# A change to a kernel

A Trainium2 kernel in Tile for eight cores. Each change is traced through the code before it is run; then its result is given, and at the end why.

## The inputs

From the reference program:

~~~python
kernel_name = 'mk_macaron_d1_jaxref_r4_582f08'
~~~

The reference program's inputs, by name, type and shape, before any split over the cores:

~~~text
L0_attn_query: bfloat16 [8, 1024, 256]
L0_attn_Wq: bfloat16 [256, 1024]
L0_attn_Wk: bfloat16 [256, 1024]
L0_attn_Wv: bfloat16 [256, 1024]
L0_attn_Wo: bfloat16 [1024, 256]
L0_attn_span_val: bfloat16 [1, 16, 1, 1]
L0_ffn_w_gate: bfloat16 [704, 256]
L0_ffn_w_up: bfloat16 [704, 256]
L0_ffn_w_down: bfloat16 [256, 704]
~~~

## The kernel

This version passes the check below.

~~~python
from concourse import bass, mybir
from concourse.masks import make_identity
DT = mybir.dt
BF, F32, F16, I16, I32 = DT.bfloat16, DT.float32, DT.float16, DT.int16, DT.int32
A = mybir.AluOpType
AF = mybir.ActivationFunctionType
PSUM = bass.MemoryType.PSUM
NT = 8
D = 256
FF = 704
H = 16
ROUND_C = 1.5 * 2.0**32
SUB = 2.0**14
def input_shard_spec():
    allm = ("core_a", "core_b", "hbm")
    return {
        "L0_attn_query": (allm, None, None),
        "L0_ffn_w_down": (allm, None),
    }
class K:
    def __init__(self, tc, ins, outs):
        self.tc, self.nc, self.ins, self.out = tc, tc.nc, ins, outs[0]
    def newton_rstd(self, var, n, eps):
        nc, sm = self.nc, self.small
        v = sm.tile([128, n], F32, name="nv")
        nc.gpsimd.tensor_scalar(out=v[:], in0=var, scalar1=eps, scalar2=None, op0=A.add)
        y = sm.tile([128, n], F32, name="ny")
        nc.gpsimd.tensor_tensor(out=y[:], in0=v[:], in1=self.mhalf[:, 0:n], op=A.pow)
        return y
    def ln_stats(self, src, tiles, need_bias):
        nc, sm = self.nc, self.small
        n = len(tiles)
        st = sm.tile([128, n, 6], F32, name="st")
        mv = sm.tile([128, n, 2], F32, name="mv")
        for i, t in enumerate(tiles):
            nc.vector.bn_stats(out=st[:, i, :], in_=src[:, t, :])
            nc.vector.bn_aggr(out=mv[:, i, :], in_=st[:, i, :])
        rs = self.newton_rstd(mv[:, :, 1], n, 1e-5)
        nb = None
        if need_bias:
            nm = sm.tile([128, n], F32, name="nm")
            nc.gpsimd.tensor_scalar(out=nm[:], in0=mv[:, :, 0], scalar1=-1.0, scalar2=None, op0=A.mult)
            nb = sm.tile([128, n], F32, name="nb")
            nc.gpsimd.tensor_tensor(out=nb[:], in0=nm[:], in1=rs[:], op=A.mult)
        return mv, rs, nb
    def quant(self, src, T, B, floor, tag):
        nc, qp = self.nc, self.qp
        n = 16 * B
        m = qp.tile([128, T, n], BF, name="m_" + tag)
        nc.vector.tensor_scalar(out=m[:].bitcast(I16), in0=src.bitcast(I16), scalar1=0x7FFF, scalar2=None,
                                op0=A.bitwise_and)
        w = 8 * B
        while w >= B:
            nc.vector.tensor_tensor(out=m[:, :, 0:w], in0=m[:, :, 0:w], in1=m[:, :, w : 2 * w], op=A.max)
            w //= 2
        sc = qp.tile([128, T, B], BF, name="sc_" + tag)
        nc.vector.tensor_scalar(out=sc[:], in0=m[:, :, 0:B], scalar1=SUB / 6.0, scalar2=SUB * floor,
                                op0=A.mult, op1=A.max)
        inv = qp.tile([128, T, B], BF, name="inv_" + tag)
        with nc.allow_low_precision("block scale kept in bf16"):
            nc.vector.reciprocal(out=inv[:], in_=sc[:])
        xn = qp.tile([128, T, n], F16, name="xn_" + tag)
        def bc(t):
            return t[:].unsqueeze(2).broadcast_to([128, T, 16, B])
        def v4(t):
            return t.rearrange("p t (j b) -> p t j b", b=B)
        nc.vector.tensor_tensor(out=v4(xn[:]), in0=v4(src), in1=bc(inv), op=A.mult)
        nc.vector.tensor_scalar(out=xn[:].bitcast(I16), in0=xn[:].bitcast(I16), scalar1=ROUND_C, scalar2=ROUND_C,
                                op0=A.add, op1=A.subtract)
        q = qp.tile([128, T, n], BF, name="q_" + tag)
        nc.vector.tensor_tensor(out=v4(q[:]), in0=v4(xn[:]), in1=bc(sc), op=A.mult)
        return q
    def quant_weight(self, src, P, T, out_view, M):
        nc, wp = self.nc, self.wprep
        m = wp.tile([128, T], F32, name="wm")
        nc.vector.tensor_reduce(out=m[0:P, :], in_=src, axis=mybir.AxisListType.X, op=A.max, apply_absolute_value=True)
        sc = wp.tile([128, T], F32, name="wsc")
        nc.vector.tensor_scalar(out=sc[0:P, :], in0=m[0:P, :], scalar1=SUB / 6.0, scalar2=SUB * 1e-12,
                                op0=A.mult, op1=A.max)
        inv = wp.tile([128, T], F32, name="winv")
        nc.vector.reciprocal(out=inv[0:P, :], in_=sc[0:P, :])
        xn = wp.tile([128, T, 16], F16, name="wxn")
        nc.vector.tensor_tensor(out=xn[0:P], in0=src, in1=inv[0:P, :].unsqueeze(2).broadcast_to([P, T, 16]), op=A.mult)
        nc.vector.tensor_scalar(out=xn[0:P].bitcast(I16), in0=xn[0:P].bitcast(I16), scalar1=ROUND_C,
                                scalar2=ROUND_C, op0=A.add, op1=A.subtract)
        nc.vector.tensor_tensor(
            out=out_view, in0=xn[0:P].rearrange("p (m b) j -> p m b j", m=M),
            in1=sc[0:P, :].rearrange("p (m b) -> p m b", m=M).unsqueeze(3).broadcast_to([P, M, T // M, 16]), op=A.mult)
    def wtile(self, shape, dt, name):
        return self.pf.tile(shape, dt, name=name, tag="f")
    def prep_weights(self):
        nc, tc, ins = self.nc, self.tc, self.ins
        pid = nc.sync.partition_id()
        gu = self.wprep.tile([128, 2, D], BF, name="gu")
        for m, key in enumerate(("L0_ffn_w_gate", "L0_ffn_w_up")):
            v = ins[key][:, :].rearrange("(b j) k -> j b k", j=16)
            for j2 in range(2):
                nc.sync.dma_start(out=gu[j2 * 44 : (j2 + 1) * 44, m, :],
                                  in_=v[bass.ds(pid * 2 + j2, 1), :, :].squeeze(0))
        x0 = self.x0
        qv = ins["L0_attn_query"][0].rearrange("(t p) d -> p t d", p=128)
        nc.scalar.dma_start(out=x0[:, 0:2, :], in_=qv[:, 0:2, :])
        wd = self.wprep.tile([32, FF], BF, name="wd")
        nc.scalar.dma_start(out=wd[:], in_=ins["L0_ffn_w_down"][:, :])
        self.span = self.const.tile([128, H], BF, name="span")
        nc.scalar.dma_start(out=self.span[:], in_=ins["L0_attn_span_val"][:, :, 0, 0].broadcast_to([128, H]))
        nc.scalar.dma_start(out=x0[:, 2:8, :], in_=qv[:, 2:8, :])
        guq = self.wprep.tile([128, 2, D], BF, name="guq")
        self.quant_weight(gu[0:88].rearrange("p m (b j) -> p (m b) j", j=16), 88, 32,
                          guq[0:88].rearrange("p m (j b) -> p m b j", j=16), 2)
        send1 = self.wprep.tile([128, 2, 2, 88], BF, name="send1")
        pt = self.wtile([128, 2, 2, 88], BF, "pt1")
        for m in range(2):
            for c in range(2):
                nc.tensor.transpose(pt[:, m, c, :], guq[0:88, m, 128 * c : 128 * c + 128], self.ident[0:88, 0:88])
        nc.vector.tensor_copy(out=send1[:], in_=pt[:])
        yield
        wdq = self.wprep.tile([32, FF], BF, name="wdq")
        self.quant_weight(wd[:].rearrange("p (b j) -> p b j", j=16), 32, 44,
                          wdq[:].rearrange("p (m j b) -> p m b j", j=16, m=1), 1)
        send2 = self.wprep.tile([128, 6, 32], BF, name="send2")
        pt2 = self.wtile([128, 6, 32], BF, "pt2")
        for c in range(6):
            lo = 128 * c if c < 5 else FF - 128
            nc.tensor.transpose(pt2[:, c, :], wdq[:, lo : lo + 128], self.ident[0:32, 0:32])
        nc.vector.tensor_copy(out=send2[:], in_=pt2[:])
        nc.vector.memset(send2[0:64, 5, :], 0.0)
        with tc.collective(replica_groups=[list(range(8))], shared_outs=[self.wgu[:], self.wdn[:]], sems=2) as cc:
            n1 = cc.remote_dma_broadcast_einops(self.wgu[:], send1[:].rearrange("p a b c -> p (a b c)"),
                                                remote_sem=cc.sems[0], repeat="R p f -> S p R f")
            n2 = cc.remote_dma_broadcast_einops(self.wdn[:], send2[:].rearrange("p a b -> p (a b)"),
                                                remote_sem=cc.sems[1], repeat="R p f -> S p R f")
            cc.wait_inc(cc.sems[0], n1, acquire=[self.wgu[:]])
            cc.wait_inc(cc.sems[1], n2, acquire=[self.wdn[:]])
    def load_weights(self):
        nc, ins = self.nc, self.ins
        wgu = self.wgu[:].rearrange("p r (m c n) -> p r m c n", m=2, c=2)
        for c in range(2):
            for m in range(2):
                nc.gpsimd.tensor_copy(out=self.wc[:, c, m, :].rearrange("p (r n) -> p r n", r=8), in_=wgu[:, :, m, c, :])
        for i, key in enumerate(("L0_attn_Wq", "L0_attn_Wk", "L0_attn_Wv")):
            nc.sync.dma_start(out=self.wqkv[:, i, :, :], in_=ins[key][:, :].rearrange("(c p) n -> p c n", p=128))
        nc.scalar.dma_start(out=self.wo[:], in_=ins["L0_attn_Wo"][:, :].rearrange("(c p) n -> p c n", p=128))
    def prep_mask(self):
        nc = self.nc
        span = self.span
        io = self.const.tile([128, NT], F32, name="io")
        nc.gpsimd.iota(io[:], pattern=[[128, NT]], base=0, channel_multiplier=1, allow_small_or_imprecise_dtypes=True)
        sp32 = self.const.tile([128, H], F32, name="sp32")
        nc.gpsimd.tensor_scalar(out=sp32[:], in0=span[:], scalar1=1024.0, scalar2=None, op0=A.mult)
        mk = self.mask
        nc.vector.tensor_tensor(out=mk[:], in0=sp32[:].unsqueeze(1).broadcast_to([128, NT, H]),
                                in1=io[:].unsqueeze(2).broadcast_to([128, NT, H]), op=A.add)
        nc.vector.tensor_scalar(out=mk[:], in0=mk[:], scalar1=1.0 / 33.0, scalar2=0.0, op0=A.mult, op1=A.max)
        nc.vector.tensor_scalar(out=mk[:], in0=mk[:], scalar1=1.0, scalar2=None, op0=A.min)
        nc.vector.tensor_scalar(out=self.vp[:, :, :, 64], in0=mk[:], scalar1=1e-8, scalar2=None, op0=A.add)
    def normalise(self, src, t, out, mv, rs, nb, i, act):
        nc = self.nc
        in0 = src[:, t, :]
        if len(out.shape) == 3:
            in0 = in0.rearrange("p (b j) -> p b j", j=16)
        if act:
            nc.scalar.activation(out=out, in_=in0, func=AF.Identity, scale=rs[:, i : i + 1], bias=nb[:, i : i + 1])
        else:
            nc.vector.tensor_scalar(out=out, in0=in0, scalar1=mv[:, i, 0:1], scalar2=rs[:, i : i + 1],
                                    op0=A.subtract, op1=A.mult)
    def ffn_x(self, src, tiles, act):
        nc = self.nc
        n = len(tiles)
        mv, rs, nb = self.ln_stats(src, tiles, act)
        xh = self.qp.tile([128, 2, D], BF, name="xh")
        for i, t in enumerate(tiles):
            self.normalise(src, t, xh[:, i, :].rearrange("p (j b) -> p b j", j=16), mv, rs, nb, i, act)
        xq = self.quant(xh[:, 0:n, :], n, 16, 1e-12, "x")
        xqT = self.act.tile([128, 2, 2, 128], BF, name="xqT", bufs=4)
        pt = self.pf.tile([128, 2, 2, 128], BF, name="ptx", tag="f")
        for i in range(n):
            for c in range(2):
                nc.tensor.transpose(pt[:, c, i, :], xq[:, i, 128 * c : 128 * c + 128], self.ident[:])
        self.copy(xqT[:, :, 0:n, :], pt[:, :, 0:n, :], act)
        self.xqT[tiles[0]] = xqT
        yield
    def copy(self, out, in_, act):
        if act:
            self.nc.scalar.copy(out=out, in_=in_)
        else:
            self.nc.vector.tensor_copy(out=out, in_=in_)
    def ffn_gu1(self, tiles):
        nc = self.nc
        xqT = self.xqT[tiles[0]]
        wgu = self.wgu[:].rearrange("p r (m c n) -> p r m c n", m=2, c=2)
        hh = self.qp.tile([128, 2, FF], BF, name="hh")
        self.hh[tiles[0]] = hh
        for i in range(2):
            for hf in range(2):
                pw = self.ps.tile([128, 2, 512], F32, name="gpw", tag="s")
                for m in range(2):
                    for c in range(2):
                        nc.tensor.matmul(pw[:, m, 0:352], lhsT=xqT[:, c, i, :],
                                         rhs=wgu[:, 4 * hf : 4 * hf + 4, m, c, :], start=(c == 0), stop=(c == 1))
                s = self.qp.tile([128, 352], BF, name="sg")
                nc.scalar.activation(out=s[:], in_=pw[:, 0, 0:352], func=AF.Silu)
                nc.vector.tensor_tensor(out=hh[:, i, 352 * hf : 352 * hf + 352], in0=s[:], in1=pw[:, 1, 0:352], op=A.mult)
                yield
    def ffn_gu2(self, tiles, wide=False):
        nc = self.nc
        xqT = self.xqT[tiles[0]]
        hh = self.qp.tile([128, 2, FF], BF, name="hh")
        self.hh[tiles[0]] = hh
        for i in range(len(tiles)):
            for k, (lo, w) in enumerate(((0, 256), (256, 256), (512, 192))):
                if wide and k % 2:
                    ps = self.ps.tile([128, 2, 512], F32, name="gpw", tag="s")[:, 0, :]
                else:
                    ps = self.pf.tile([128, 512], F32, name="gps", tag="f")[:]
                ps = ps.rearrange("p (m n) -> p m n", m=2)[:, :, 0:w]
                for c in range(2):
                    nc.tensor.matmul(ps, lhsT=xqT[:, c, i, :], rhs=self.wc[:, c, :, lo : lo + w],
                                     start=(c == 0), stop=(c == 1))
                th = self.qp.tile([128, 352], BF, name="th")
                nc.scalar.activation(out=th[:, 0:w], in_=ps[:, 0, :], func=AF.Tanh, scale=0.5)
                s = self.qp.tile([128, 352], BF, name="sg")
                nc.vector.scalar_tensor_tensor(out=s[:, 0:w], in0=th[:, 0:w], scalar=1.0, in1=ps[:, 0, :],
                                               op0=A.add, op1=A.mult)
                nc.vector.tensor_tensor(out=hh[:, i, lo : lo + w], in0=s[:, 0:w], in1=ps[:, 1, :], op=A.mult)
                yield
    def ffn_dn(self, tiles, finish, floor, split, act):
        nc = self.nc
        hh = self.hh[tiles[0]]
        n = len(tiles)
        wdn = self.wdn[:].rearrange("p r (c n) -> p r c n", c=6)
        if not split:
            hq = self.quant(hh[:, 0:n, :], n, 44, floor, "h")
        for i in range(n):
            if split:
                hqi = self.quant(hh[:, i : i + 1, :], 1, 44, floor, "h")[:, 0, :]
            else:
                hqi = hq[:, i, :]
            pt = self.pf.tile([128, 6, 128], BF, name="pth", tag="f")
            for c in range(6):
                lo = 128 * c if c < 5 else FF - 128
                nc.tensor.transpose(pt[:, c, :], hqi[:, lo : lo + 128], self.ident[:])
            hT = self.act.tile([128, 6, 128], BF, name="hT")
            self.copy(hT[:], pt[:], act)
            dps = self.pf.tile([128, 512], F32, name="dps", tag="f")
            for c in range(6):
                nc.tensor.matmul(dps[:, 0:D], lhsT=hT[:, c, :], rhs=wdn[:, :, c, :], start=(c == 0), stop=(c == 5))
            finish(tiles[i], dps[:, 0:D])
            yield
    def qkv(self, tiles):
        nc = self.nc
        t0 = tiles[0]
        mv, rs, nb = self.ln_stats(self.x1, tiles, True)
        xl = self.qp.tile([128, 2, D], BF, name="xl")
        for i, t in enumerate(tiles):
            self.normalise(self.x1, t, xl[:, i, :], mv, rs, nb, i, True)
        pool, tag = self.po, "o"
        pt = pool.tile([128, 2, 2, 128], BF, name="ptl", tag=tag)
        for i in range(2):
            for c in range(2):
                nc.tensor.transpose(pt[:, c, i, :], xl[:, i, 128 * c : 128 * c + 128], self.ident[:])
        xT = self.act.tile([128, 2, 2, 128], BF, name="xT")
        self.copy(xT[:], pt[:], True)
        yield
        for g in range(4):
            ps = self.ps.tile([128, 2, 2, 256], F32, name="qps", tag="s")
            for k in range(2):
                for m in range(2):
                    for c in range(2):
                        nc.tensor.matmul(ps[:, k, m, :],
                                         lhsT=self.wqkv[:, m, c, 128 * (2 * g + k) : 128 * (2 * g + k) + 128],
                                         rhs=xT[:, c, :, :], start=(c == 0), stop=(c == 1))
            nc.scalar.copy(out=self.qk[:, 2 * g : 2 * g + 2, :, 128 * t0 : 128 * t0 + 256], in_=ps[:])
            i, hf = divmod(g, 2)
            t = tiles[i]
            ps = pool.tile([128, 512], F32, name="vps", tag=tag)
            for c in range(2):
                nc.tensor.matmul(ps[:], lhsT=xT[:, c, i, :], rhs=self.wqkv[:, 2, c, 512 * hf : 512 * hf + 512],
                                 start=(c == 0), stop=(c == 1))
            nc.vector.tensor_tensor(out=self.vp[:, t, 8 * hf : 8 * hf + 8, 0:64],
                                    in0=ps[:].rearrange("p (h d) -> p h d", d=64),
                                    in1=self.mask[:, t, 8 * hf : 8 * hf + 8].unsqueeze(2).broadcast_to([128, 8, 64]),
                                    op=A.mult)
            yield
    def scores(self, tiles, chunks, hp):
        nc = self.nc
        t0, n = tiles[0], len(tiles)
        q0, q1 = 128 * t0, 128 * t0 + 128 * n
        P = self.pp.tile([128, 4, 2, 512], BF, name="P")
        for ci, (w, parts) in enumerate(chunks):
            sp = self.ps.tile([128, 2, 512], F32, name="sps", tag="s")
            for kt, off, lo in parts:
                for a in range(2):
                    r = slice(64 * a, 64 * a + 64)
                    nc.tensor.matmul(sp[:, a, off : off + 128 * n - lo],
                                     lhsT=self.qk[r, hp, 1, 128 * kt : 128 * kt + 128],
                                     rhs=self.qk[r, hp, 0, q0 + lo : q1], start=True, stop=True)
            nc.scalar.activation(out=P[:, ci, :, 0:w], in_=sp[:, :, 0:w], func=AF.Exp, scale=1.0 / 64)
            for kt, off, lo in parts:
                if kt >= t0:
                    dg = P[:, ci, :, off : off + 128]
                    nc.gpsimd.affine_select(out=dg, in_=dg, pattern=[[0, 2], [1, 128]], compare_op=A.is_ge,
                                            fill=0.0, base=0, channel_multiplier=-1)
        return P
    def attn(self, tiles):
        nc = self.nc
        t0, n = tiles[0], len(tiles)
        chunks, parts, off = [], [], 0
        for kt in range(tiles[-1] + 1):
            lo = max(0, 128 * (kt - t0))
            if off + 128 * n - lo > 512:
                chunks.append((off, parts))
                parts, off = [], 0
            parts.append((kt, off, lo))
            off += 128 * n - lo
        chunks.append((off, parts))
        where = {kt: (ci, off, lo) for ci, (_, parts) in enumerate(chunks) for kt, off, lo in parts}
        ot = self.act.tile([128, 8, 2, 128], BF, name="ot")
        Ps = {0: self.scores(tiles, chunks, 0)}
        for hp in range(8):
            if hp < 7:
                Ps[hp + 1] = self.scores(tiles, chunks, hp + 1)
            P = Ps.pop(hp)
            o = self.po.tile([128, 512], F32, name="ops", tag="o")
            for a in range(2):
                for i, t in enumerate(tiles):
                    for kt in range(t + 1):
                        ci, off, lo = where[kt]
                        off += 128 * i - lo
                        nc.tensor.matmul(o[:, 130 * a + 65 * i : 130 * a + 65 * i + 65],
                                         lhsT=P[:, ci, a, off : off + 128],
                                         rhs=self.vp[:, kt, 2 * hp + a, :], start=(kt == 0), stop=(kt == t))
            ov = o[:, 0:260].rearrange("p (a i d) -> p a i d", a=2, i=2)[:, :, 0:n, :]
            rec = self.small.tile([128, 2, 2], F32, name="rec")
            nc.vector.reciprocal(out=rec[:, :, 0:n], in_=ov[:, :, :, 64])
            on = self.qp.tile([128, 2, 2, 64], BF, name="on")
            nc.vector.tensor_tensor(out=on[:, 0:n].rearrange("p i a d -> p a i d"), in0=ov[:, :, :, 0:64],
                                    in1=rec[:, :, 0:n].unsqueeze(3).broadcast_to([128, 2, n, 64]), op=A.mult)
            pt = o[:, 264:392].bitcast(BF).rearrange("p (i q) -> p i q", i=2)
            for i in range(n):
                nc.tensor.transpose(pt[:, i, :], on[:, i, :, :].rearrange("p a d -> p (a d)"), self.ident[:])
            self.copy(ot[:, hp, 0:n, :], pt[:, 0:n, :], False)
            yield
        for i, t in enumerate(tiles):
            ps = self.po.tile([128, 512], F32, name="wops", tag="o")
            for hp in range(8):
                nc.tensor.matmul(ps[:, 0:D], lhsT=ot[:, hp, i, :], rhs=self.wo[:, hp, :], start=(hp == 0), stop=(hp == 7))
            nc.vector.tensor_tensor(out=self.x2[:, t, :], in0=self.x1[:, t, :], in1=ps[:, 0:D], op=A.add)
        yield
    def fin1(self, t, ps):
        self.nc.vector.scalar_tensor_tensor(out=self.x1[:, t, :], in0=ps, scalar=0.5 if t < 4 else 0.25, in1=self.x0[:, t, :],
                                            op0=A.mult, op1=A.add)
    def fin2(self, t, ps):
        self.nc.vector.scalar_tensor_tensor(out=self.xo[:, t, :], in0=ps, scalar=0.25,
                                            in1=self.x2[:, t, :], op0=A.mult, op1=A.add)
    def send(self, tiles):
        nc, tc = self.nc, self.tc
        n = len(tiles)
        every = self.gat.tile([128, 8, n * D], BF, name="every%d" % n)
        with tc.collective(replica_groups=[list(range(8))], shared_outs=[every[:]], sems=1) as cc:
            n1 = cc.remote_dma_broadcast_einops(every[:], self.xo[:, tiles[0] : tiles[0] + n, :].rearrange("p t d -> p (t d)"),
                                                remote_sem=cc.sems[0], repeat="R p f -> S p R f")
            cc.wait_inc(cc.sems[0], n1, acquire=[every[:]])
        for i, t in enumerate(tiles):
            nc.sync.dma_start(out=self.out[:, 128 * t : 128 * t + 128, :].rearrange("r p d -> p r d"),
                              in_=every[:, :, D * i : D * i + D])
    def run(self):
        from contextlib import ExitStack
        tc, nc = self.tc, self.nc
        with ExitStack() as es:
            pool = lambda name, bufs, **k: es.enter_context(tc.tile_pool(name=name, bufs=bufs, **k))
            self.const = pool("const", 1)
            self.wprep = pool("wprep", 1)
            self.small = pool("small", 3)
            self.qp = pool("qp", 2)
            self.act = pool("act", 2)
            self.pp = pool("pp", 3)
            self.ps = pool("ps", 2, space=PSUM)
            self.po = pool("po", 2, space=PSUM)
            self.pf = pool("pf", 2, space=PSUM)
            self.gat = pool("gat", 1)
            c = self.const
            self.ident = c.tile([128, 128], BF, name="ident")
            self.x0 = c.tile([128, NT, D], BF, name="x0")
            self.x1 = c.tile([128, NT, D], F32, name="x1")
            self.x2 = c.tile([128, NT, D], F32, name="x2")
            self.wc = c.tile([128, 2, 2, FF], BF, name="wc")
            self.hh = {}
            self.xo = c.tile([128, NT, D], BF, name="xo")
            self.xqT = {}
            self.wgu = c.tile([128, 8, 352], BF, name="wgu")
            self.wdn = c.tile([128, 8, 192], BF, name="wdn")
            self.wqkv = c.tile([128, 3, 2, 1024], BF, name="wqkv")
            self.wo = c.tile([128, 8, D], BF, name="wo")
            self.mask = c.tile([128, NT, H], F32, name="mask")
            self.vp = c.tile([128, NT, H, 65], BF, name="vp")
            self.qk = c.tile([128, 8, 2, 1024], BF, name="qk")
            make_identity(nc, self.ident[:])
            self.mhalf = c.tile([128, NT], F32, name="mhalf")
            nc.gpsimd.memset(self.mhalf[:], -0.5)
            blocks = [[2 * b, 2 * b + 1] for b in range(4)]
            def drain(*gens):
                for g in gens:
                    for _ in g:
                        pass
            def weave(*gens):
                live = [[g, n, 0] for g, n in gens]
                while live:
                    e = min(live, key=lambda e: e[2] / e[1])
                    e[2] += 1
                    try:
                        next(e[0])
                    except StopIteration:
                        live.remove(e)
            def seq(*gens):
                for g in gens:
                    yield from g
            x1 = lambda b: self.ffn_x(self.x0, blocks[b], True)
            gu1 = lambda b: self.ffn_gu1(blocks[b]) if b < 2 else self.ffn_gu2(blocks[b])
            dn1 = lambda b, split=False: self.ffn_dn(blocks[b], self.fin1, 1e-12 if b < 2 else 2e-12, split, True)
            qkv = lambda b: self.qkv(blocks[b])
            def f2(tiles, last=False):
                yield from self.ffn_x(self.x2, tiles, last)
                yield from self.ffn_gu2(tiles, last)
                yield from self.ffn_dn(tiles, self.fin2, 2e-12, False, last)
                self.send(tiles)
            pw = self.prep_weights()
            next(pw)
            drain(x1(0), pw, x1(1))
            self.load_weights()
            self.prep_mask()
            drain(gu1(0), x1(2), gu1(1), dn1(0, True), x1(3))
            weave((qkv(0), 5), (seq(gu1(2), dn1(1)), 8))
            weave((self.attn([0, 1]), 9), (gu1(3), 6))
            weave((qkv(1), 5), (dn1(2), 2))
            weave((self.attn([2, 3]), 9), (seq(dn1(3), f2([0, 1])), 11))
            drain(qkv(2), qkv(3))
            weave((self.attn([4, 5]), 9), (f2([2, 3]), 9))
            weave((self.attn([6]), 9), (f2([4, 5]), 9))
            weave((self.attn([7]), 9), (f2([6]), 5))
            drain(f2([7], True))
def kernel(tc, ins, outs):
    K(tc, ins, outs).run()
~~~

## The check

Each version is built for the chip and then run in the instruction-level simulator with its race detector on. The run must end, and the outputs must be finite and agree with the reference within bounds. A version can fail by a data race, a semaphore race, a deadlock, NaN or inf, wrong values, a read of memory that it has not written, or a refusal by the build. The simulator fills memory that was never written with NaN and refuses most reads of bytes that still belong to an earlier tile. Tile gives a tile its slot at its first write; tiles of one tag take their slots in the order in which the code first writes them, while other ready work may be reordered; a deadlock over slots is found when the kernel is built.

## Change 1, to the kernel above

~~~diff
--- before.py
+++ after.py
@@ -44,48 +44,65 @@
             nc.gpsimd.tensor_tensor(out=nb[:], in0=nm[:], in1=rs[:], op=A.mult)
         return mv, rs, nb
     def quant(self, src, T, B, floor, tag):
+        q = self.qp.tile([128, T, 16 * B], BF, name="q_" + tag)
+        for _ in self.quant_steps(src, T, B, floor, tag, q[:]):
+            pass
+        return q
+    def quant_steps(self, src, T, B, floor, tag, q):
         nc, qp = self.nc, self.qp
         n = 16 * B
         m = qp.tile([128, T, n], BF, name="m_" + tag)
         nc.vector.tensor_scalar(out=m[:].bitcast(I16), in0=src.bitcast(I16), scalar1=0x7FFF, scalar2=None,
                                 op0=A.bitwise_and)
+        yield
         w = 8 * B
         while w >= B:
             nc.vector.tensor_tensor(out=m[:, :, 0:w], in0=m[:, :, 0:w], in1=m[:, :, w : 2 * w], op=A.max)
             w //= 2
+            yield
         sc = qp.tile([128, T, B], BF, name="sc_" + tag)
         nc.vector.tensor_scalar(out=sc[:], in0=m[:, :, 0:B], scalar1=SUB / 6.0, scalar2=SUB * floor,
                                 op0=A.mult, op1=A.max)
+        yield
         inv = qp.tile([128, T, B], BF, name="inv_" + tag)
         with nc.allow_low_precision("block scale kept in bf16"):
             nc.vector.reciprocal(out=inv[:], in_=sc[:])
+        yield
         xn = qp.tile([128, T, n], F16, name="xn_" + tag)
         def bc(t):
             return t[:].unsqueeze(2).broadcast_to([128, T, 16, B])
         def v4(t):
             return t.rearrange("p t (j b) -> p t j b", b=B)
         nc.vector.tensor_tensor(out=v4(xn[:]), in0=v4(src), in1=bc(inv), op=A.mult)
+        yield
         nc.vector.tensor_scalar(out=xn[:].bitcast(I16), in0=xn[:].bitcast(I16), scalar1=ROUND_C, scalar2=ROUND_C,
                                 op0=A.add, op1=A.subtract)
-        q = qp.tile([128, T, n], BF, name="q_" + tag)
-        nc.vector.tensor_tensor(out=v4(q[:]), in0=v4(xn[:]), in1=bc(sc), op=A.mult)
-        return q
+        yield
+        nc.vector.tensor_tensor(out=v4(q), in0=v4(xn[:]), in1=bc(sc), op=A.mult)
+        yield
     def quant_weight(self, src, P, T, out_view, M):
         nc, wp = self.nc, self.wprep
         m = wp.tile([128, T], F32, name="wm")
         nc.vector.tensor_reduce(out=m[0:P, :], in_=src, axis=mybir.AxisListType.X, op=A.max, apply_absolute_value=True)
+        yield
         sc = wp.tile([128, T], F32, name="wsc")
         nc.vector.tensor_scalar(out=sc[0:P, :], in0=m[0:P, :], scalar1=SUB / 6.0, scalar2=SUB * 1e-12,
                                 op0=A.mult, op1=A.max)
+        yield
         inv = wp.tile([128, T], F32, name="winv")
+        yield
         nc.vector.reciprocal(out=inv[0:P, :], in_=sc[0:P, :])
+        yield
         xn = wp.tile([128, T, 16], F16, name="wxn")
         nc.vector.tensor_tensor(out=xn[0:P], in0=src, in1=inv[0:P, :].unsqueeze(2).broadcast_to([P, T, 16]), op=A.mult)
+        yield
         nc.vector.tensor_scalar(out=xn[0:P].bitcast(I16), in0=xn[0:P].bitcast(I16), scalar1=ROUND_C,
                                 scalar2=ROUND_C, op0=A.add, op1=A.subtract)
+        yield
         nc.vector.tensor_tensor(
             out=out_view, in0=xn[0:P].rearrange("p (m b) j -> p m b j", m=M),
             in1=sc[0:P, :].rearrange("p (m b) -> p m b", m=M).unsqueeze(3).broadcast_to([P, M, T // M, 16]), op=A.mult)
+        yield
     def wtile(self, shape, dt, name):
         return self.pf.tile(shape, dt, name=name, tag="f")
     def prep_weights(self):
@@ -105,42 +122,50 @@
         self.span = self.const.tile([128, H], BF, name="span")
         nc.scalar.dma_start(out=self.span[:], in_=ins["L0_attn_span_val"][:, :, 0, 0].broadcast_to([128, H]))
         nc.scalar.dma_start(out=x0[:, 2:8, :], in_=qv[:, 2:8, :])
+        self.gu, self.wd = gu, wd
+    def prep_gu(self):
+        nc, gu = self.nc, self.gu
         guq = self.wprep.tile([128, 2, D], BF, name="guq")
-        self.quant_weight(gu[0:88].rearrange("p m (b j) -> p (m b) j", j=16), 88, 32,
-                          guq[0:88].rearrange("p m (j b) -> p m b j", j=16), 2)
-        send1 = self.wprep.tile([128, 2, 2, 88], BF, name="send1")
+        yield from self.quant_weight(gu[0:88].rearrange("p m (b j) -> p (m b) j", j=16), 88, 32,
+                                     guq[0:88].rearrange("p m (j b) -> p m b j", j=16), 2)
+        self.send1 = self.wprep.tile([128, 2, 2, 88], BF, name="send1")
         pt = self.wtile([128, 2, 2, 88], BF, "pt1")
         for m in range(2):
             for c in range(2):
                 nc.tensor.transpose(pt[:, m, c, :], guq[0:88, m, 128 * c : 128 * c + 128], self.ident[0:88, 0:88])
-        nc.vector.tensor_copy(out=send1[:], in_=pt[:])
-        yield
+        yield
+        nc.vector.tensor_copy(out=self.send1[:], in_=pt[:])
+        yield
+    def prep_wd(self):
+        nc, wd = self.nc, self.wd
         wdq = self.wprep.tile([32, FF], BF, name="wdq")
-        self.quant_weight(wd[:].rearrange("p (b j) -> p b j", j=16), 32, 44,
-                          wdq[:].rearrange("p (m j b) -> p m b j", j=16, m=1), 1)
-        send2 = self.wprep.tile([128, 6, 32], BF, name="send2")
+        self.send2 = self.wprep.tile([128, 6, 32], BF, name="send2")
+        nc.vector.memset(self.send2[0:64, 5, :], 0.0)
+        yield from self.quant_weight(wd[:].rearrange("p (b j) -> p b j", j=16), 32, 44,
+                                     wdq[:].rearrange("p (m j b) -> p m b j", j=16, m=1), 1)
         pt2 = self.wtile([128, 6, 32], BF, "pt2")
         for c in range(6):
             lo = 128 * c if c < 5 else FF - 128
             nc.tensor.transpose(pt2[:, c, :], wdq[:, lo : lo + 128], self.ident[0:32, 0:32])
-        nc.vector.tensor_copy(out=send2[:], in_=pt2[:])
-        nc.vector.memset(send2[0:64, 5, :], 0.0)
-        with tc.collective(replica_groups=[list(range(8))], shared_outs=[self.wgu[:], self.wdn[:]], sems=2) as cc:
-            n1 = cc.remote_dma_broadcast_einops(self.wgu[:], send1[:].rearrange("p a b c -> p (a b c)"),
-                                                remote_sem=cc.sems[0], repeat="R p f -> S p R f")
-            n2 = cc.remote_dma_broadcast_einops(self.wdn[:], send2[:].rearrange("p a b -> p (a b)"),
-                                                remote_sem=cc.sems[1], repeat="R p f -> S p R f")
-            cc.wait_inc(cc.sems[0], n1, acquire=[self.wgu[:]])
-            cc.wait_inc(cc.sems[1], n2, acquire=[self.wdn[:]])
+        yield
+        nc.vector.tensor_copy(out=self.send2[:, 0:5, :], in_=pt2[:, 0:5, :])
+        nc.vector.tensor_copy(out=self.send2[64:128, 5, :], in_=pt2[64:128, 5, :])
+        yield
+    def exchange(self, dst, src):
+        with self.tc.collective(replica_groups=[list(range(8))], shared_outs=[dst[:]], sems=1) as cc:
+            n = cc.remote_dma_broadcast_einops(dst[:], src, remote_sem=cc.sems[0], repeat="R p f -> S p R f")
+            cc.wait_inc(cc.sems[0], n, acquire=[dst[:]])
     def load_weights(self):
         nc, ins = self.nc, self.ins
+        for i, key in enumerate(("L0_attn_Wq", "L0_attn_Wk", "L0_attn_Wv")):
+            nc.sync.dma_start(out=self.wqkv[:, i, :, :], in_=ins[key][:, :].rearrange("(c p) n -> p c n", p=128))
+        nc.scalar.dma_start(out=self.wo[:], in_=ins["L0_attn_Wo"][:, :].rearrange("(c p) n -> p c n", p=128))
+    def copy_weights(self):
+        nc = self.nc
         wgu = self.wgu[:].rearrange("p r (m c n) -> p r m c n", m=2, c=2)
         for c in range(2):
             for m in range(2):
                 nc.gpsimd.tensor_copy(out=self.wc[:, c, m, :].rearrange("p (r n) -> p r n", r=8), in_=wgu[:, :, m, c, :])
-        for i, key in enumerate(("L0_attn_Wq", "L0_attn_Wk", "L0_attn_Wv")):
-            nc.sync.dma_start(out=self.wqkv[:, i, :, :], in_=ins[key][:, :].rearrange("(c p) n -> p c n", p=128))
-        nc.scalar.dma_start(out=self.wo[:], in_=ins["L0_attn_Wo"][:, :].rearrange("(c p) n -> p c n", p=128))
     def prep_mask(self):
         nc = self.nc
         span = self.span
@@ -164,14 +189,16 @@
         else:
             nc.vector.tensor_scalar(out=out, in0=in0, scalar1=mv[:, i, 0:1], scalar2=rs[:, i : i + 1],
                                     op0=A.subtract, op1=A.mult)
-    def ffn_x(self, src, tiles, act):
+    def ffn_x(self, src, tiles, act, stats=None):
         nc = self.nc
         n = len(tiles)
-        mv, rs, nb = self.ln_stats(src, tiles, act)
+        mv, rs, nb = stats or self.ln_stats(src, tiles, act)
         xh = self.qp.tile([128, 2, D], BF, name="xh")
         for i, t in enumerate(tiles):
             self.normalise(src, t, xh[:, i, :].rearrange("p (j b) -> p b j", j=16), mv, rs, nb, i, act)
-        xq = self.quant(xh[:, 0:n, :], n, 16, 1e-12, "x")
+            yield
+        xq = self.qp.tile([128, 2, 16 * 16], BF, name="q_x")
+        yield from self.quant_steps(xh[:, 0:n, :], n, 16, 1e-12, "x", xq[:, 0:n, :])
         xqT = self.act.tile([128, 2, 2, 128], BF, name="xqT", bufs=4)
         pt = self.pf.tile([128, 2, 2, 128], BF, name="ptx", tag="f")
         for i in range(n):
@@ -424,12 +451,27 @@
                 yield from self.ffn_gu2(tiles, last)
                 yield from self.ffn_dn(tiles, self.fin2, 2e-12, False, last)
                 self.send(tiles)
-            pw = self.prep_weights()
-            next(pw)
-            drain(x1(0), pw, x1(1))
-            self.load_weights()
+            def alternate(*gens):
+                gens = list(gens)
+                while gens:
+                    for g in list(gens):
+                        try:
+                            next(g)
+                        except StopIteration:
+                            gens.remove(g)
+            self.prep_weights()
+            with tc.manual_schedule(engines={mybir.EngineType.DVE}):
+                st = [self.ln_stats(self.x0, blocks[b], b > 0) for b in range(2)]
+                xs = [self.ffn_x(self.x0, blocks[b], b > 0, st[b]) for b in range(2)]
+                alternate(self.prep_gu(), xs[0])
+                self.exchange(self.wgu, self.send1[:].rearrange("p a b c -> p (a b c)"))
+                self.load_weights()
+                alternate(seq(self.prep_wd(), xs[1]), seq(gu1(0)))
+                self.exchange(self.wdn, self.send2[:].rearrange("p a b -> p (a b)"))
+            drain(gu1(1), dn1(0, True))
+            self.copy_weights()
             self.prep_mask()
-            drain(gu1(0), x1(2), gu1(1), dn1(0, True), x1(3))
+            drain(x1(2), x1(3))
             weave((qkv(0), 5), (seq(gu1(2), dn1(1)), 8))
             weave((self.attn([0, 1]), 9), (gu1(3), 6))
             weave((qkv(1), 5), (dn1(2), 2))
~~~

### Trace

1. Hunks in order.
   - `quant` becomes a wrapper that allocates `q_`+tag and drains a new generator `quant_steps`, which takes the output as an AP.
   - `quant_weight` becomes a generator (tags `wm`, `wsc`, `winv`, `wxn`, pool `wprep`, one slot each).
   - `prep_weights` now issues only loads and stores `self.gu`, `self.wd`. `prep_gu` and `prep_wd` are generators (`guq`, `send1`, `pt1`; `wdq`, `send2`, `pt2`).
   - The zeroing of `send2[0:64, 5, :]` moves to the front, and the copy splits in two.
   - One collective with two semaphores becomes two calls of `exchange`, one semaphore each.
   - `load_weights` loses the `wc` copies to `copy_weights`.
   - `ffn_x` takes `stats`, yields inside, and allocates `q_x` as `[128, 2, 256]`.
   - `run` adds `alternate`, a `tc.manual_schedule` block over DVE, and a new order of phases.

2. `quant` and `quant_steps`. For tag "h", B = 44: n = 704, and the `w` loop runs 352, 176, 88, 44, then 22 < 44 ends it. The first max reads columns 0..703, all written by the bitwise_and. The last leaves the maxima in `m[:, :, 0:44]`, which `sc` reads. `v4(q)` now gets `q[:]`, an AP, as `v4(q[:])` did. The wrapper's `for _ in ...: pass` exhausts the generator, so the final multiply is issued before `return q`. `tile()` for `q` comes earlier, but its slot is taken at that multiply, so its place among slots is unchanged.

3. Is any generator called without being iterated? `quant_weight` is called twice, both with `yield from`. `quant_steps` is called in `quant` (looped) and in `ffn_x` (`yield from`). `prep_weights` has no `yield` left, so the plain call executes. `ln_stats`, `exchange`, `load_weights` and `copy_weights` are plain functions. None is dropped.

4. `send2` coverage. It is `[128, 6, 32]`. The memset writes partitions 0..63 of chunk 5; `send2[:, 0:5, :]` writes chunks 0..4 on all partitions; `send2[64:128, 5, :]` writes the rest. Every byte the broadcast reads is written, and the three regions are disjoint. For c = 5, lo = 576, so partitions 0..63 would repeat columns 576..639 already in chunk 4; they are zero as before. `pt2` is fully written by six transposes. The new copy starts at partition 64 on both sides and reads bf16 PSUM into SBUF. The Trainium skill's PSUM page allows VectorE to read any dtype there at element alignment, and chunk 5 starts at byte 320.

5. Statistics. `st[0]` comes from `ln_stats(self.x0, [0, 1], False)`: `nb` is None, and `xs[0]` has `act` False, so `normalise` uses `mv` and `rs` on VectorE and never indexes `nb`. `st[1]` has `act` True and a built `nb`. A nonempty tuple is truthy, so `stats or ...` does not recompute. Both forms compute (x − mean)·rstd, with rounding differences only. `small` has three slots per tag and two sets are alive. The next set, in `x1(2)`, takes a third slot; the set after it waits for readers that stand earlier in code.

6. `alternate(self.prep_gu(), xs[0])`, by hand.
   - Trip 1: the `wm` reduce; tile 0 normalised.
   - Trip 3: `winv` is only named, with nothing issued; `xs[0]` issues its bitwise_and.
   - Trip 8: four transposes into `pt1`. Trip 9: its copy to `send1`.
   - `xs[0]` has 2 + 10 quant yields, so trip 13 issues the `ptx` transposes, the VectorE copy and `self.xqT[0] = xqT`.
   
   The generator lists shrink safely because `for g in list(gens)` walks a copy. `self.send1` exists and is filled before `exchange` traces its read.

7. Could tag "f" (two slots) lock with VectorE in fixed order? First writes run `pt1`, `ptx` of block 0, `pt2`, `ptx` of block 1. `pt2` needs `pt1` released, whose sole reader is the `send1` copy, earlier on VectorE. `ptx` of block 1 needs the first `ptx` released, whose reader is the VectorE copy in trip 13, also earlier. Each wait points backward in the code order, so no cycle arises.

8. Second `alternate`: `seq(prep_wd, xs[1])` against `gu1(0)`. Trip 1 issues the `send2` memset and the `wm` reduce, then four `gpw` matmul pairs' worth of work, Silu, and the VectorE product into `hh`. That product stalls VectorE until `wgu` has arrived. Does the arrival depend on a later VectorE instruction of some core? Each core's part needs `send1`, copied in the first `alternate`, and the `wdn` exchange comes after. So no core waits on work queued behind the stall. `gu1` has four trips, then the other generator continues alone. The third `gpw` needs the first released, again by earlier reads. `xqT[0]` was set in step 6 before `gu1`'s body begins.

9. One-slot tags in `wprep`. `wm`, `wsc`, `winv`, `wxn` are reused by `prep_wd`, starting after `prep_gu` has ended. Their readers are VectorE instructions already issued, and Tile places the wait for release. Shapes `[128, 32]` and `[128, 44]` share a slot sized to the larger, as before. `guq` and `send1` have their own tags, so the `wgu` broadcast's source is not overwritten.

10. Two collectives. Each names its own `shared_outs` and waits on its own `cc.sems[0]` for its own count with `acquire=[dst[:]]`. Might increments of one meet the other's wait? The lines show a separate context with separate `sems` each time; how the builder assigns and clears those is not printed. `send` uses this very one-semaphore form repeatedly. Readers: `gu1` reads `wgu` after the first exchange in code, `copy_weights` likewise, and `dn1(0, True)` reads `wdn` after the second. All are traced after the `wait_inc` that acquires their bytes.

11. New later order. `gu1(1)` needs `xqT[2]`, set by `xs[1]`, which the second `alternate` exhausts. `copy_weights` precedes `gu1(2)`, the first reader of `wc`. `prep_mask` precedes `qkv(0)`, the first reader of `mask`. `hh` has two slots: blocks 0 and 1, then block 2 takes block 0's after `dn1(0, True)` is traced. `xqT` has four slots for four blocks, and `f2([0, 1])` takes block 0's, long read.

12. Extra yields in `ffn_x` alter the weaves, as in `f2` against `attn`. Within a weave only one `ffn_x` runs, so the `_x` tags and "f" keep one user, while `attn` uses "o", "s", `on`, `P`. Each weave ends only when `live` is empty, so `x2` tiles are traced before the `f2` that reads them. With `f2([6])`, n = 1: `xq[:, 0:1, :]` is written, and only i = 0 is transposed.

13. Legality. PSUM pools still total 4 + 2 + 2 = 8 banks. No two-input VectorE instruction gains operands in different quadrants. `tc.manual_schedule` and its treatment of collectives inside the block are not printed; nothing in the lines shows a refusal.

14. Weighing. No line yields a fault. The riskiest new access is `gu1(0)`'s product in the fixed VectorE order while it awaits `wgu`; it closes by `alternate(self.prep_gu(), xs[0])`, which puts every core's `send1` copy earlier. The residual risk is a deadlock or builder refusal around the manual block. The forecast is a pass.

Verdict before the run: it passes the check (chance of passing: 80 in 100).

### Result

The version passed the check.

## Why change 1 passed

A near version read memory that it had not written, or went out of bounds:

~~~text
concourse.bass_interp.WorkerFailure: Worker process crashed during simulation: 1 (exit code 1), 2 (exit code 1), 3 (exit code 1), 4 (exit code 1), 5 (exit code 1), 6 (exit code 1), 7 (exit code 1), 8 (exit code 1)
Worker 1 raised RuntimeError: Attempt to read data for sbuf tensor wgu_130 (id: 12) accessed memory that's uninitialized
(The other workers' errors are in this exception's `raised`, and on stderr.)
~~~

From that version to this one:

~~~diff
--- before.py
+++ after.py
@@ -152,13 +152,8 @@
         nc.vector.tensor_copy(out=self.send2[64:128, 5, :], in_=pt2[64:128, 5, :])
         yield
-    def exchange(self):
-        tc = self.tc
-        with tc.collective(replica_groups=[list(range(8))], shared_outs=[self.wgu[:], self.wdn[:]], sems=2) as cc:
-            n1 = cc.remote_dma_broadcast_einops(self.wgu[:], self.send1[:].rearrange("p a b c -> p (a b c)"),
-                                                remote_sem=cc.sems[0], repeat="R p f -> S p R f")
-            n2 = cc.remote_dma_broadcast_einops(self.wdn[:], self.send2[:].rearrange("p a b -> p (a b)"),
-                                                remote_sem=cc.sems[1], repeat="R p f -> S p R f")
-            cc.wait_inc(cc.sems[0], n1, acquire=[self.wgu[:]])
-            cc.wait_inc(cc.sems[1], n2, acquire=[self.wdn[:]])
+    def exchange(self, dst, src):
+        with self.tc.collective(replica_groups=[list(range(8))], shared_outs=[dst[:]], sems=1) as cc:
+            n = cc.remote_dma_broadcast_einops(dst[:], src, remote_sem=cc.sems[0], repeat="R p f -> S p R f")
+            cc.wait_inc(cc.sems[0], n, acquire=[dst[:]])
     def load_weights(self):
         nc, ins = self.nc, self.ins
@@ -470,7 +465,8 @@
                 xs = [self.ffn_x(self.x0, blocks[b], b > 0, st[b]) for b in range(2)]
                 alternate(self.prep_gu(), xs[0])
+                self.exchange(self.wgu, self.send1[:].rearrange("p a b c -> p (a b c)"))
                 self.load_weights()
                 alternate(seq(self.prep_wd(), xs[1]), seq(gu1(0)))
-                self.exchange()
+                self.exchange(self.wdn, self.send2[:].rearrange("p a b -> p (a b)"))
             drain(gu1(1), dn1(0, True))
             self.copy_weights()
~~~

The easiest place to break was the first read of `wgu`. In `alternate(seq(self.prep_wd(), xs[1]), seq(gu1(0)))` the first turn of `gu1(0)` already issues matmuls with `rhs=wgu[:, 4 * hf : 4 * hf + 4, m, c, :]`.

The deciding rule is a settled fact about the tools: `cc.wait_inc` executes nothing by default and, of the accesses of the buffers in `acquire=`, delays only the later ones. The broadcast must therefore stand before those matmuls in code. `self.exchange(self.wgu, ...)` stands there, right after `alternate(self.prep_gu(), xs[0])` has filled `send1`.

In the near version one `exchange()` carried both weights and stood after that `alternate`, because `send2` is filled only inside it. The matmuls of `gu1(0)` then had no earlier writer of `wgu`, which fits "wgu_130 ... accessed memory that's uninitialized"; the message does not name the instruction, but the code has no other read of `wgu` before that `exchange()`: `gu1(1)` and `copy_weights` stand after it. Splitting the collective lets `wgu` go early while `wdn` goes after `send2`. `wdn` is first read in `dn1(0, True)`, after the second exchange.

The kernel before the change was protected by `drain(x1(0), pw, x1(1))`, which traced the whole collective before `gu1(0)`.

The arrival of `wgu` does not depend on VectorE work behind the stalled `gu1(0)` instructions, since the `send1` copy comes earlier. No run on a chip is shown.

The trace in hindsight. The forecast was right. Step 10 decided it: `gu1` reads `wgu` after the first exchange in code. Step 14 chose the stall of `gu1(0)` as the main risk and closed it with the `send1` copy; the near run shows that the place of `self.exchange(self.wgu, ...)` was the critical line.

Step 8 is false in "four `gpw` matmul pairs' worth of work": one turn issues 2 × 2 = 4 matmuls, two start/stop pairs, into one `gpw` tile.

Steps 10 and 13 left semaphore assignment and `tc.manual_schedule` open as unprinted. The result settles, for this version under the check, that the build accepts the block and that neither semaphore race nor deadlock was reported.

To carry over. When a consumer of broadcast data is moved earlier in a Tile kernel, check that the collective writing that buffer, with its `acquire=`, still stands before the consumer's first traced read. If the collective also carries data that is prepared later, check each buffer separately.
